# A change to a kernel

A Trainium2 kernel in raw Bass. Each change is traced through the code before it is run; then its result is given, and at the end why.

## The inputs

From the reference program:

~~~python
kernel_name = 'mk_gnn_preln_d2_gnn_r16_4d0414'
~~~

The reference program's inputs, by name, type and shape:

~~~text
x: float32 [6250, 128]
src: int32 [200000]
dst: int32 [200000]
L0_gnn_ln1_w: float32 [128]
L0_gnn_ln1_b: float32 [128]
L0_gnn_W_att: float32 [128, 130]
L0_gnn_hr_w: float32 [130, 128]
L0_gnn_hr_b: float32 [128]
L0_gnn_in_w: float32 [128]
L0_gnn_in_b: float32 [128]
L0_gnn_w1: float32 [128, 512]
L0_gnn_b1: float32 [512]
L0_gnn_w2: float32 [512, 128]
L0_gnn_b2: float32 [128]
L1_gnn_W1: float32 [128, 128]
L1_gnn_b1: float32 [128]
L1_gnn_g1: float32 [128]
L1_gnn_be1: float32 [128]
L1_gnn_W2: float32 [128, 128]
L1_gnn_b2: float32 [128]
L1_gnn_g2: float32 [128]
L1_gnn_be2: float32 [128]
L1_gnn_W3: float32 [128, 128]
L1_gnn_b3: float32 [128]
~~~

## The kernel

This version passes the check below. Parts that the changes do not touch are left out, as marked.

~~~python
import concourse.bass as bass
from concourse import mybir
from concourse.alu_op_type import AluOpType as ALU
from contextlib import ExitStack
F32 = mybir.dt.float32
BF16 = mybir.dt.bfloat16
FP16 = mybir.dt.float16
I32 = mybir.dt.int32
ACT = mybir.ActivationFunctionType
AX = mybir.AxisListType
ds = bass.ds
P = 128
D = 128
N = 6250
E = 200000
NT = -(-N // P)
NP = NT * P
N_LAST = N - (NT - 1) * P
H, DH = 10, 13
HD = H * DH
BATCH = 7
NB = NT // BATCH
BW = BATCH * D
GC = 8
GE = GC * P
NG = -(-E // GE)
# ... lines 27 to 31 left out
NA = SUB // HALF
NH = NP // HALF
SC = 2
# ... lines 35 to 45 left out
TAB = NP + P
# ... lines 47 to 49 left out
UN = 4
GRP = 512
# ... lines 52 to 58 left out
WD = 64
MID = WD // 2
WA = HD + H + 1
# ... lines 62 to 66 left out
def gnn_program(nc, t):
    out = t["out"]
    dram = lambda name, shape, dt: nc.dram_tensor(name, shape, dt).ap()
    dst_pad = dram("dst_pad", (FRONT + EX + FRONT,), I32)
    src_pad = dram("src_pad", (EX,), I32)
# ... lines 72 to 78 stand in the diff
    parts_tab = dram("parts_tab", (NP, 3 * D), BF16)
    dis_tab = dram("dis_tab", (NP,), F32)
    hnT_dram = dram("hnT_dram", (D, NP), F32)
    top = ExitStack()
    with top:
        def sb(name, shape, dt, on=top):
            return on.enter_context(nc.sbuf_tensor(name, shape, dt))
# ... lines 86 to 88 left out
        def sem(name):
            held.append(nc.alloc_semaphore(name))
            return held[-1]
# ... lines 92 to 96 left out
        ident = sb("ident", [P, P], F32)
# ... lines 98 to 108 left out
        g = dict(dst_pad=dst_pad, src_pad=src_pad, edge_key=edge_key, ft_tab=ft_tab, row_tab=row_tab,
                 agg_tab=agg_tab, edge_score=edge_score, adj=adj, hnT_dram=hnT_dram,
# ... lines 111 to 119 left out
        g["b1"], g["b2"] = spare[:, 0, 4 * D:4 * D + 4], spare[:, 0, 4 * D + 4:4 * D + 5]
        g["hr_3"] = spare[0:BATCH * R3, 2, 0:BATCH * D].rearrange("p (b d) -> p b d", d=D)
        with ExitStack() as lists:
            g["src_all"] = sb("src_all", [P, NG, GC], I32, lists)
# ... lines 124 to 130 stand in the diff
            attention(nc, t, sb, pb, sem, g)
            stage_over()
        g["hT"] = sb("hT", [D, NP], F32)
# ... lines 134 to 140 left out
            g["raw"] = sb("raw", [P, NT, WA], F32, mid)
# ... lines 142 to 148 left out
def settle(engine, steps_taken):
    engine.sem_inc(steps_taken, 1)
class Chain:
    def __init__(self, engine, semaphore, base=0):
        self.engine, self.sem, self.n, self.base = engine, semaphore, 0, base
    def __call__(self, ins):
        self.n += 1
        ins.then_inc(self.sem, 1)
        self.engine.wait_ge(self.sem, self.base + self.n)
def prelude(nc, t, sb, pb, sem, g, ln_batch):
    dst_pad, src_pad, edge_key, ft_tab, row_tab, agg_tab, hnT_dram = (g[k] for k in (
        "dst_pad", "src_pad", "edge_key", "ft_tab", "row_tab", "agg_tab", "hnT_dram"))
    x_sb, ident, ident_bf, ones, eps, irr_part, src_all, sched, shared, spots, key_cols, low_cols = (
# ... lines 162 to 171 left out
    with ExitStack() as c:
# ... lines 173 to 175 left out
        zero_f = sb("zero_f", [P, TAB // P // 10 * WA], F32, c)
# ... lines 177 to 195 left out
        bases = sb("bases", [1, NG], I32, c)
        lasts = sb("lasts", [1, NG], I32, c)
        last_f = sb("last_f", [1, NG], F32, c)
        odd = sb("odd", [1, NG + NH], F32, c)
        base_f = sb("base_f", [1, NG], F32, c)
        delta_f = sb("delta_f", [1, NG], F32, c)
# ... lines 202 to 208 stand in the diff
        start_at = sb("start_at", [P, BLOCKS], I32, c)
        key_rows = sb("key_rows", [P, BELOW, SW, 2], F32, c)
        lnx, lnh = ln_batch("na", c), ln_batch("nb", c)
        w_att = sb("w_att", [D, HD], F32, c)
# ... lines 213 to 219 left out
        base_ps = pb("base_ps", [P, 512], F32, c)
# ... lines 221 to 230 left out
        x_in = [sem(f"pr_x_in{i}") for i in range(NB)]
# ... lines 232 to 241 left out
        def wait(engine, semaphore, value):
            if value > 0:
                engine.wait_ge(semaphore, value)
        def load_edges(engine, to, src, fill, done):
            for r0, r1 in ((0, MANY), (MANY, FULL)):
                engine.dma_start(to[r0:r1, :], src[r0 * EJ:r1 * EJ].rearrange("(p j) -> p j", j=EJ)).then_inc(done, 16)
            engine.dma_start(to[FULL:FULL + 1, 0:REST], src[FULL * EJ:E].rearrange("(a j) -> a j", a=1)).then_inc(done, 16)
            engine.dma_start(to[FULL:FULL + 1, REST:EJ], fill[0:1, :]).then_inc(done, 16)
        def load_groups(engine, to, src, fill, done):
# ... lines 251 to 256 left out
            engine.dma_start(to[GH - 1:GH, 1, GREST:GE], fill[0:1, 0:GE - GREST]).then_inc(done, 16)
        @block.gpsimd
        def _(pool):
# ... lines 260 to 262 left out
            nc.gpsimd.iota(thr[:], [[HALF, NH + 1]], base=0, channel_multiplier=0,
                           allow_small_or_imprecise_dtypes=True).then_inc(s["pool_const"], 1)
            nc.gpsimd.memset(fill_neg[:], -1)
# ... lines 266 to 272 stand in the diff
                                         base=0, pattern=[[-1, P]], channel_multiplier=1))
            nc.gpsimd.iota(strip_no[:], [[KSTEP, P]], base=0, channel_multiplier=0, allow_small_or_imprecise_dtypes=True)
            nc.gpsimd.tensor_copy(ident_bf[:], ident[:]).then_inc(s["pool_const"], 1)
# ... lines 276 to 296 left out
        def _(sp):
# ... lines 298 to 304 left out
            for i in range(NB - 1):
                sp.dma_start(x_sb[:, tiles(i), :], t["x"][i * BW:(i + 1) * BW, :].rearrange("(b p) d -> p b d", p=P)
                             ).then_inc(x_in[i], 16)
            sp.dma_start(x_sb[:, (NB - 1) * BATCH:NT - 1, :], t["x"][(NB - 1) * BW:(NT - 1) * P, :]
                         .rearrange("(b p) d -> p b d", p=P)).then_inc(x_in[NB - 1], 16)
            sp.dma_start(x_sb[0:N_LAST, NT - 1, :], t["x"][(NT - 1) * P:N, :]).then_inc(x_in[NB - 1], 16)
            sp.wait_ge(s["pool_filled"], 1)
            sp.dma_start(edge_key[EP:EX, :].rearrange("(p j) k -> p (j k)", p=P),
# ... lines 313 to 320 stand in the diff
            sp.dma_start(dst_pad[FRONT:FRONT + E].rearrange("(a b) -> a b", a=16),
                         t["dst"].rearrange("(a b) -> a b", a=16)).then_inc(s["pads_out"], 16)
            sp.dma_start(src_pad[0:E].rearrange("(a b) -> a b", a=16),
                         t["src"].rearrange("(a b) -> a b", a=16)).then_inc(s["pads_out"], 16)
            tail = EX - E + FRONT
            sp.dma_start(dst_pad[FRONT + E:FRONT + EX + FRONT].rearrange("(a b) -> a b", a=16),
                         fill_no[:, 0:tail // 16]).then_inc(s["pads_out"], 16)
            sp.dma_start(src_pad[E:EX].rearrange("(a b) -> a b", a=16),
                         fill_zero[:, 0:(EX - E) // 16]).then_inc(s["pads_out"], 16)
            sp.dma_start(dst_pad[0:FRONT].rearrange("(a b) -> a b", a=1), fill_neg[:]).then_inc(s["pads_out"], 16)
            for i in range(NB):
# ... lines 332 to 334 left out
                sp.dma_start(hnT_dram[:, i * BW:(i + 1) * BW], hnT[u][:].rearrange("f b p -> f (b p)")
                             ).then_inc(hn_out[u], 16)
                sp.wait_ge(s["ft_sb"], i + 1)
                sp.dma_start(ft_tab[i * BW:(i + 1) * BW, :].rearrange("(b p) f -> p b f", p=P), ft[u][:]
                             ).then_inc(ft_out[u], 16)
                if i == 3:
                    sp.wait_ge(s["rows_made"], 1)
# ... lines 342 to 348 stand in the diff
        @block.vector
        def _(dve):
            link = Chain(dve, s["dve_chain"])
            def x_stats(i):
                dve.wait_ge(x_in[i], 16 if i < NB - 1 else 32)
# ... lines 354 to 373 left out
            def turned_features(i):
# ... lines 375 to 379 left out
                nc.vector.tensor_scalar(hnT[i % 2][:, 0:4, :].rearrange("f b p -> f (b p)"), T_ps[:, 0, :], lnw[:], lnb[:],
                                        ALU.mult, ALU.add).then_inc(s["hnT_a"], 1)
            def key_columns(b):
                m = in_block(b)
                to = key_cols[:, b * P // NA:(b * P + m) // NA].rearrange("p g a c -> p c (g a)")
# ... lines 385 to 414 left out
            def fetch_places():
# ... lines 416 to 418 left out
                nc.vector.tensor_scalar(start_at[0:NH % P, BLOCKS - 1:], cnt_ps[0:NH % P, BLOCKS - 1:BLOCKS], 2.0 * COARSE,
                                        None, ALU.mult).then_inc(s["start_at_made"], 1)
            def turned_sources():
                for n in range(4):
                    half, c0 = n // 2, 4 * (n % 2)
                    dve.wait_ge(s["turned"], n + 1)
# ... lines 425 to 467 left out
            def find_falls():
                nc.vector.tensor_tensor(falls[:, 0:EJ - 1], dst_s[:, 0:EJ - 1], dst_s[:, 1:EJ], ALU.is_gt)
                link(nc.vector.tensor_tensor(falls[:, EJ - 1:EJ], dst_s[:, EJ - 1:EJ], nxt[:], ALU.is_gt))
                nc.vector.tensor_reduce(falls_n[:], falls, AX.X, ALU.add).then_inc(s["falls_made"], 1)
            def oddities():
                spans, strips = odd[:, 0:NG], odd[:, NG:NG + NH]
                nc.vector.tensor_tensor(strips, start_f[:, 1:NH + 1], start_f[:, 0:NH], ALU.subtract)
                link(nc.vector.tensor_tensor(spans, last_f[:], base_f[:], ALU.subtract))
                nc.vector.tensor_scalar(spans, spans, float(WD - 1), None, ALU.is_gt)
# ... lines 477 to 483 stand in the diff
            link(nc.vector.memset(ones[:], 1.0))
            nc.vector.tensor_copy(ones_bf[:], ones[:]).then_inc(s["filled"], 1)
            counts()
# ... lines 487 to 518 left out
        def _(act):
# ... lines 520 to 523 left out
            with nc.allow_non_contiguous_dma(reason="first and last destination of every group, and of every row"):
                of_group = t["dst"][0:(NG - 1) * GE].rearrange("(g e) -> e g", e=GE)
                act.dma_start(lasts[0:1, 0:NG - 1], of_group[GE - 1:GE, :]).then_inc(s["ends_in"], 16)
                act.dma_start(bases[0:1, 0:NG - 1], of_group[0:1, :]).then_inc(s["ends_in"], 16)
                act.dma_start(nxt[0:FULL - 1, :], t["dst"][EJ:FULL * EJ].rearrange("(p j) -> p j", j=EJ)[:, 0:1]
                              ).then_inc(s["ends_in"], 16)
            act.dma_start(lasts[0:1, NG - 1:NG], t["dst"][E - 1:E].rearrange("(a b) -> a b", a=1)).then_inc(s["ends_in"], 16)
# ... lines 531 to 536 left out
            def root(i, ln, var, used, done):
                act.wait_ge(var, i + 1)
                wait(act, used, i)
                nc.scalar.activation(ln["sd"][:], ln["mv"][:, :, 1], ACT.Sqrt, bias=eps[:]).then_inc(done, 1)
            def rectified(i):
                act.wait_ge(s["neg1"], i + 1)
                wait(act, s["hnT_ps"], i - 2)
                for b in range(BATCH):
                    last = nc.scalar.activation(h[i % 3][:, b, :], x_sb[:, i * BATCH + b, :], ACT.Relu,
                                                bias=lnx["nb"][:, b:b + 1], scale=lnx["rs"][:, b:b + 1])
                last.then_inc(s["h"], 1)
            def normal(i):
                act.wait_ge(s["neg2"], i + 1)
                for b in range(BATCH):
                    last = nc.scalar.activation(h[i % 3][:, b, :], h[i % 3][:, b, :], ACT.Identity,
                                                bias=lnh["nb"][:, b:b + 1], scale=lnh["rs"][:, b:b + 1])
                last.then_inc(s["u"], 1)
            def turned_features(i):
# ... lines 555 to 559 left out
                nc.scalar.activation(hnT[i % 2][:, 4:7, :].rearrange("f b p -> f (b p)"), T_ps[:, 1, 0:384], ACT.Identity,
                                     bias=lnb[:], scale=lnw[:]).then_inc(s["hnT_b"], 1)
# ... lines 562 to 568 left out
            def low_columns(b):
                m = in_block(b)
                to = low_cols[:, b * P // NA:(b * P + m) // NA].rearrange("p g a c -> p c (g a)")
# ... lines 572 to 592 left out
        def _(pe):
# ... lines 594 to 601 left out
            def turn_sources(n):
                half, c0 = n // 2, 4 * (n % 2)
# ... lines 604 to 608 left out
                last.then_inc(s["turned"], 1)
# ... lines 610 to 637 left out
            def turn_keys(b):
# ... lines 639 to 641 left out
                for f in range(2):
                    for k in range(SC):
                        at = (f * SC + k) * m
# ... lines 645 to 647 left out
            for i in CYCLES:
# ... lines 649 to 654 left out
                if i == 2:
                    pe.wait_ge(s["spots_made"], 1)
                    nc.tensor.transpose(base_ps[0:5, 0:P], spot_cols[:], ident[:]).then_inc(s["spots_turned"], 1)
# ... lines 658 to 665 left out
def attention(nc, t, sb, pb, sem, g):
    ft_tab, row_tab, agg_tab, adj, sched, src_all, shared, ident, ident_bf, spots, key_cols, low_cols = (g[k] for k in (
# ... lines 668 to 674 left out
    OU = 5
    SU = 3
    LAG = 3
    QS = 2
    QC = QS * SC
    HC = GC // 2
    RS = float(DH) ** -0.5
    EX_AT = 256
    with ExitStack() as c:
# ... lines 684 to 686 left out
        fts = [sb(f"fts{u}", [P, GC, HD], F32, c) for u in range(FU)]
        ohdT = sb("ohdT", [P, UN, 512], F32, c)
        oh = sb("oh", [P, OU, HC, 2, WD], F32, c)
        prod = sb("prod", [P, GC, HD], F32, c)
        score = sb("score", [P, SU, GC * H + 1], F32, c)
# ... lines 692 to 701 stand in the diff
        lo_iota = sb("lo_iota", [P, P], FP16, c)
        ohk = sb("ohk", [P, 2, NA * SC, KEYS], BF16, c)
        ohl = sb("ohl", [P, 2, NA * SC, P], BF16, c)
# ... lines 705 to 708 left out
        ftd_ps = pb("ftd_ps", [P, 2, 512], F32, c)
        near_ps = pb("near_ps", [P, 512], F32, c)
        agg_ps = pb("agg_ps", [P, 512], F32, c)
        most_ps = pb("most_ps", [P, 512], F32, c)
# ... lines 713 to 716 left out
        win_in = [sem(f"win_in{u}") for u in range(UN)]
# ... lines 718 to 729 left out
        class Group:
            def __init__(self, n):
                self.n, self.j, self.u, self.s = n, n // UN, n % UN, n % 2
                self.f, self.o, self.c = n % FU, n % OU, n % SU
            def at(self, d):
                return Group(self.n + d)
            def exists(self):
# ... lines 737 to 744 stand in the diff
        @block.sync
        def _(sp):
            sp.wait_ge(consts, 4)
# ... lines 748 to 755 stand in the diff
                               (w2[:], t["L0_gnn_w2"].rearrange("(f p) d -> p f d", p=P))):
                    sp.dma_start(to, at).then_inc(weights_in, 16)
                with nc.allow_non_contiguous_dma(reason="a bias, one value per partition"):
# ... lines 759 to 761 left out
                for b in range(BATCH):
                    sp.dma_start(hr_3[b * R3:(b + 1) * R3 - 1, b, :], t["L0_gnn_hr_w"][P:HD, :]).then_inc(weights_in, 16)
                    sp.dma_start(hr_3[(b + 1) * R3 - 1:(b + 1) * R3, b, :],
                                 t["L0_gnn_hr_b"].rearrange("(a d) -> a d", a=1)).then_inc(weights_in, 16)
            for j in range(NG // UN):
                _, base = nc.values_load_multi_w_load_instructions(
                    sched[:, j, :], engines=[mybir.EngineType.SP], min_val=0, max_val=NP,
                    skip_runtime_bounds_check_because="node numbers, at most NP")
                for u in range(UN):
                    n = j * UN + u
                    if u % 2 == 0:
                        if j:
                            sp.wait_ge(close_done, n - UN + 2)
                        sp.dma_start(rows[0:4, u:u + 2, :], row_tab[n:n + 2].rearrange("g r e -> r g e")
                                     ).then_inc(rows_in[u // 2], 16)
                    if n >= UN:
                        sp.wait_ge(ftd_done, 4 * (n - UN) + 4)
                    sp.dma_start(win[:, u, :], ft_tab[ds(base[u], WD), :].unsqueeze(0).to_broadcast([2, WD, HD])
                                 ).then_inc(win_in[u], 16)
                    if n >= BACK:
                        store(n - BACK, base[UN + u])
                    if n == WEIGHTS_AT:
                        node_weights()
# ... lines 785 to 791 stand in the diff
        def _(pool):
            nc.gpsimd.iota(iota_sb[:, 0:KEYS], [[1, KEYS]], base=0, channel_multiplier=0,
                           allow_small_or_imprecise_dtypes=True)
            nc.gpsimd.iota(iota_sb[:, KEYS:KEYS + P], [[1, P]], base=0, channel_multiplier=0,
                           allow_small_or_imprecise_dtypes=True)
            nc.gpsimd.iota(lo_iota[:], [[1, P]], base=0, channel_multiplier=0, allow_small_or_imprecise_dtypes=True
# ... lines 798 to 809 left out
        def _(dve):
            nc.vector.memset(score[:, 0, GC * H:GC * H + 1], NEG).then_inc(consts, 1)
# ... lines 812 to 814 left out
            nc.vector.memset(fade[:], 1.0).then_inc(consts, 1)
# ... lines 816 to 822 left out
            for s in range(2):
                nc.vector.memset(terms[:, s, :, WA - 1:WA], 1.0).then_inc(consts, 1)
# ... lines 825 to 835 left out
            def key_one_hots(k, q):
                at = slice(q * QC, (q + 1) * QC)
                nc.vector.tensor_tensor(ohk[:, k.s, at, :], key_no.unsqueeze(1).to_broadcast([P, QC, KEYS]),
                                        columns(key_cols, k)[:, at].unsqueeze(2).to_broadcast([P, QC, KEYS]), ALU.is_equal
                                        ).then_inc(keys_done, 1)
            def highest(k):
                dve.wait_ge(turned, k.n + 1)
                if k.after(2):
                    dve.wait_ge(spread, k.n - 1)
                nc.vector.tensor_reduce(most[:, k.s:k.s + 1], turned_row(k), AX.X, ALU.max).then_inc(most_done, 1)
            def products(k, c0, n):
                by_half = lambda a: a.rearrange("p (a c) f -> p a c f", a=2)[:, :, c0:c0 + n, :]
                nc.vector.tensor_tensor(by_half(prod[:]), ftd_ps[:, :, 0:n * HD].rearrange("p a (c f) -> p a c f", f=HD),
                                        by_half(fts[k.f][:]), ALU.mult).then_inc(prod_done, 1)
            def first_products(k):
                dve.wait_ge(gathered[k.f], 16 * GC * (k.n // FU + 1))
                dve.wait_ge(ftd_done, 4 * k.n + 2)
                if k.after(1):
                    dve.wait_ge(score_done, k.n)
                products(k, 0, HC - 1)
            def fade_boundary(k):
# ... lines 857 to 863 stand in the diff
                if k.after(2):
                    dve.wait_ge(agg_done, k.n - 1)
                nc.vector.tensor_tensor(
                    terms[:, k.s, :, 0:HD].rearrange("p c (h d) -> p c h d", d=DH),
                    fts[k.f][:].rearrange("p c (h d) -> p c h d", d=DH),
                    most_ps[:, EX_AT:EX_AT + GC * H].rearrange("p (c h) -> p c h", h=H).unsqueeze(3)
                    .to_broadcast([P, GC, H, DH]), ALU.mult
                ).then_inc(terms_done, 1)
            def last_products(k):
# ... lines 873 to 877 left out
                nc.vector.tensor_reduce(score[:, k.c, 0:GC * H], prod[:].rearrange("p c (h d) -> p (c h) d", d=DH),
                                        AX.X, ALU.add).then_inc(score_done, 1)
                dve.wait_ge(score_done, k.n + 1)
                if k.after(SU):
                    dve.wait_ge(turned, k.n - SU + 1)
                nc.vector.tensor_reduce(score[:, k.at(1).c, GC * H:GC * H + 1],
                                        score[:, k.c, :], AX.X, ALU.max).then_inc(top_done, 1)
            def body(k):
                one, two, late = k.at(-1), k.at(-2), k.at(-LAG)
                if k.exists():
                    low_one_hots(k)
                    key_one_hots(k, 0)
                    key_one_hots(k, 1)
                    key_one_hots(k, 2)
                if one.exists():
                    first_products(one)
                if two.exists():
                    highest(two)
                if k.exists():
                    key_one_hots(k, 3)
                if late.exists():
                    weighted(late)
                    if late.after(1):
                        fade_boundary(late)
                if one.exists():
# ... lines 903 to 905 left out
        def _(act):
            act.wait_ge(iotas, 1)
            def low_distances(k):
# ... lines 909 to 911 left out
                nc.scalar.copy(low[:, k.s, :], own[:, LD:NA * SC]).then_inc(lows_done, 1)
# ... lines 913 to 924 left out
            def destination_rows(k):
                act.wait_ge(near_done, k.n + 1)
                if k.after(UN):
                    act.wait_ge(ftd_done, 4 * (k.n - UN + 1))
# ... lines 929 to 935 left out
            def numerators(k):
                act.wait_ge(spread, k.n + 1)
                nc.scalar.copy(shift[:, k.s, :], most_ps[:, P:P + 2]).then_inc(shift_done, 1)
                act.wait_ge(shift_done, k.n + 1)
                if k.after(1):
                    act.wait_ge(terms_done, k.n)
# ... lines 942 to 949 stand in the diff
                                     score[:, k.c, 0:GC * H].rearrange("p (c h) -> p c h", h=H), ACT.Exp,
                                     bias=shift[:, k.s, 0:1], scale=RS).then_inc(kept_done, 1)
# ... lines 952 to 959 stand in the diff
                               adj_ps[q % 2][:, 0:QS * KEYS].rearrange("p (a t d) -> p a t d", a=QS, d=HALF)
                               ).then_inc(strip_done, 1)
            def body(k):
                nxt, late, over = k.at(1), k.at(-LAG), k.at(-LAG - 1)
                if k.exists():
                    if k.after(2):
                        act.wait_ge(strip_out[k.s], 16 * (k.j * (UN // 2) + k.u // 2))
# ... lines 967 to 994 left out
        def _(pe):
# ... lines 996 to 1020 left out
            def destination_features(k, c0, n):
                for m in range(n):
                    for half in range(2):
                        at = slice(half * WD, (half + 1) * WD)
# ... lines 1025 to 1038 left out
            def broadcast_highest(k):
                pe.wait_ge(most_done, k.n + 1)
                if k.after(1):
                    pe.wait_ge(shift_done, k.n)
                nc.tensor.matmul(most_ps[:, P:P + 2], most[:, k.s:k.s + 1].to_broadcast([1, P]), signs[:],
                                 start=True, stop=True).then_inc(spread, 1)
            def turn_highest(k):
                pe.wait_ge(top_done, k.n + 1)
                if k.after(1):
                    pe.wait_ge(most_done, k.n)
                nc.tensor.matmul(turned_row(k), score[:, k.at(1).c, GC * H:GC * H + 1], ident[:],
                                 start=True, stop=True).then_inc(turned, 1)
# ... lines 1051 to 1058 stand in the diff
                pe.wait_ge(oh_done, k.n + 1)
                if k.after(1):
                    pe.wait_ge(res_done, k.n)
                add_terms(k, range(HC))
            def later_sums(k):
                add_terms(k, range(HC, GC - 1))
            def carried(k):
                before = k.at(-1)
                pe.wait_ge(moves_done, k.n)
                nc.tensor.matmul(agg_ps[0:1, 0:WA - 1], move[:, k.s, 0:1], res[:, before.u, 0:WA - 1],
                                 start=False, stop=False)
# ... lines 1070 to 1076 stand in the diff
                if late.exists():
                    broadcast_highest(late)
                if two.exists():
                    turn_highest(two)
                if k.exists():
# ... lines 1082 to 1107 left out
def normalise(nc, t, sb, pb, sem, g):
    agg_tab, raw, dis_col, ones, irr_part, irregular = (g[k] for k in (
        "agg_tab", "raw", "dis_col", "ones", "irr_part", "irregular"))
    with ExitStack() as c:
        z = sb("no_z", [P, BATCH, H], F32, c)
# ... lines 1113 to 1126 stand in the diff
                load(sp, k)
        @block.vector
        def _(dve):
# ... lines 1130 to 1136 stand in the diff
                nc.vector.tensor_scalar(odd[:, b, H], raw[:, b, WA - 1], 255.0, None, ALU.is_gt).then_inc(marked, 1)
                if k == 0:
                    link(nc.vector.tensor_scalar(z[:], raw[:, b, HD:HD + H], 1e-30, None, ALU.max))
                    link(nc.vector.reciprocal(z[:], z[:]))
                    link(nc.vector.tensor_tensor(raw[:, b, 0:HD].rearrange("p t (h d) -> p t h d", d=DH),
                                                 raw[:, b, 0:HD].rearrange("p t (h d) -> p t h d", d=DH),
                                                 z[:].unsqueeze(3).to_broadcast([P, BATCH, H, DH]), ALU.mult))
            dve.wait_ge(marked, 2 * NB)
            nc.vector.tensor_reduce(odd_n[:], odd[:].rearrange("p t h -> p (t h)"), AX.X, ALU.add).then_inc(odd_made, 1)
            dve.wait_ge(rooted, 1)
            nc.vector.reciprocal(dis_col[:], root[:])
            dve.wait_ge(odd_sum, 1)
            link(nc.vector.tensor_tensor(irr_part[:], irr_part[:], odd_ps[0:1, 0:1], ALU.add))
            nc.vector.tensor_scalar(irregular[:], irr_part[:], FORCE_GENERAL, None, ALU.is_gt)
        @block.scalar
# ... lines 1152 to 1159 stand in the diff
            pe.wait_ge(odd_made, 1)
            nc.tensor.matmul(odd_ps[:, 0:1], ones[:], odd_n[:], start=True, stop=True).then_inc(odd_sum, 1)
def general_attention(nc, t, sb, pb, sem, g):
    src_pad, dst_pad, ft_tab, edge_score, max_tab, acc, dis_col, ident, irregular = (g[k] for k in (
        "src_pad", "dst_pad", "ft_tab", "edge_score", "max_tab", "raw", "dis_col", "ident", "irregular"))
    W = HD + H + 1
    NCH = EP // P
    with ExitStack() as c:
# ... lines 1168 to 1173 left out
        score = sb("ga_score", [P, H], F32, c)
# ... lines 1175 to 1180 left out
        most = sb("ga_most", [P, NT, H], F32, c)
        node_no = sb("ga_node_no", [P, NT], F32, c)
        tile_no = sb("ga_tile_no", [P, NT], F32, c)
        iota = sb("ga_iota", [P, P], F32, c)
        zero = sb("ga_zero", [P, H], F32, c)
        terms = sb("ga_terms", [P, W], F32, c)
        oh = sb("ga_oh", [P, P], F32, c)
# ... lines 1188 to 1196 left out
        def wait(engine, tick, semaphore, value):
            engine.wait_ge(semaphore, value)
            settle(engine, s[tick])
        def index_loads(sp, i, done):
            sp.wait_ge(s["chunk_over"], done)
            settle(sp, s["tick_sp"])
            col = lambda a, o: a[ds(i * P + o, P)].rearrange("(p c) -> p c", c=1)
            sp.dma_start(six[:], col(src_pad, 0)).then_inc(s["idx_in"], 16)
            sp.dma_start(dix[:], col(dst_pad, FRONT)).then_inc(s["idx_in"], 16)
# ... lines 1206 to 1209 left out
        def _(sp):
            flag = sp.value_load(irregular[0:1, 0:1], min_val=0, max_val=1)
            with sp.If(flag):
                with sp.Fori(0, NCH) as i:
                    index_loads(sp, i, i + 1)
                    wait(sp, "tick_sp", s["score_made"], i + 1)
                    sp.dma_start(edge_score[ds(i * P, P), :], score[:]).then_inc(s["score_out"], 16)
                    wait(sp, "tick_sp", s["score_out"], 16 * (i + 1))
                sp.wait_ge(s["chunk_over"], NCH + 1)
                sp.dma_start(max_tab[0:NP, :].rearrange("(t p) h -> p t h", p=P), most[:]).then_inc(s["max_out"], 16)
                sp.dma_start(max_tab[NP:TAB, :], zero[:]).then_inc(s["max_out"], 16)
                sp.wait_ge(s["max_out"], 32)
                with sp.Fori(0, NCH) as i:
                    index_loads(sp, i, i + NCH + 1)
                    sp.dma_start(score[:], edge_score[ds(i * P, P), :]).then_inc(s["score_in"], 16)
# ... lines 1225 to 1243 left out
        def _(dve):
            flag = dve.value_load(irregular[0:1, 0:1], min_val=0, max_val=1)
            with dve.If(flag):
# ... lines 1247 to 1250 left out
                nc.vector.memset(most[:], NEG).then_inc(s["first"], 1)
# ... lines 1252 to 1254 left out
                with dve.Fori(0, NCH) as i:
# ... lines 1256 to 1264 left out
                    with dve.Fori(0, NT) as k:
                        link = Chain(dve, s["vch"], (i * NT + k) * 4)
                        col = spread[:].rearrange("p a b e -> p (a b) e")
# ... lines 1268 to 1276 left out
                with dve.Fori(0, NCH) as i:
# ... lines 1278 to 1280 left out
                    nc.vector.tensor_tensor(score[:], score[:], m_rows[:], ALU.subtract).then_inc(s["diff"], 1)
# ... lines 1282 to 1287 left out
                    with dve.Fori(0, NT) as k:
# ... lines 1289 to 1291 left out
                        nc.vector.tensor_scalar(oh[:], iota[:], rel[:], None, ALU.is_equal).then_inc(s["oh"], 1)
# ... lines 1293 to 1306 left out
        def _(act):
            flag = act.value_load(irregular[0:1, 0:1], min_val=0, max_val=1)
            with act.If(flag):
# ... lines 1310 to 1314 left out
                nc.scalar.activation(root[:], dis_col[:], ACT.Sqrt, bias=1.0).then_inc(s["root"], 1)
# ... lines 1316 to 1330 left out
def node_update(nc, t, sb, pb, sem, g, ln_batch):
    raw, hnT_dram, x_sb, ident, eps, hT = (g[k] for k in ("raw", "hnT_dram", "x_sb", "ident", "eps", "hT"))
# ... lines 1333 to 1339 left out
    with ExitStack() as c:
# ... lines 1341 to 1378 left out
        def _(sp):
# ... lines 1380 to 1391 left out
            with nc.allow_non_contiguous_dma(reason="vectors, one value per partition"):
                col = lambda n: t["L1_gnn_" + n].rearrange("(d a) -> d a", a=1)
# ... lines 1394 to 1487 left out
        def _(act):
# ... lines 1489 to 1504 left out
            def exp_quarter(i, f):
                act.wait_ge(s["up_ps"], 4 * i + f + 1)
                wait(act, s["uT"], 4 * i + f - 1)
                nc.scalar.activation(halves(exF[f % 2][:]), (even_ps, odd_ps)[f % 2][:, :, 0:BH], ACT.Exp,
                                     bias=b1[:, f:f + 1]).then_inc(s["exF"], 1)
# ... lines 1510 to 1560 left out
        def _(pe):
# ... lines 1562 to 1578 left out
            def project(i, tiles):
                pe.wait_ge(s["elT"], i + 1)
                pe.wait_ge(hn_in[i % 2], 16 * (i // 2 + 1))
                for b in tiles:
                    at = block_of(el_ps, b)
# ... lines 1584 to 1632 left out
def convolutions(nc, t, sb, pb, sem, g):
    (adj, x_sb, ident, ident_bf, dis_col, dis_row, eps, hT, out, src_pad, dst_pad, parts_tab, irregular) = (g[k] for k in (
        "adj", "x_sb", "ident", "ident_bf", "dis_col", "dis_row", "eps", "hT", "out", "src_pad", "dst_pad", "parts_tab",
        "irregular"))
# ... lines 1637 to 1639 left out
    with ExitStack() as c:
        parts = sb("cv_parts", [P, 3, NT, D], BF16, c)
        cnt = [g["cv_cnt0"]] + [sb(f"cv_cnt{q}", [P, SPG, CMAX * SUB], BF16, c) for q in (1, 2)]
        W, bias, gam, bet = (g[k] for k in ("cv_W", "cv_bias", "cv_gam", "cv_bet"))
        stage = [sb(f"cv_stage{u}", [D, BATCH, P], F32, c) for u in range(2)]
        hs = [sb(f"cv_hs{u}", [P, BATCH, D], F32, c) for u in range(2)]
        res = sb("cv_res", [P, BATCH, D], F32, c)
# ... lines 1647 to 1651 left out
        shift = sb("cv_shift", [D, 1], F32, c)
# ... lines 1653 to 1658 left out
        oh = sb("cv_oh", [P, P], BF16, c)
        iota = sb("cv_iota", [P, P], F32, c)
# ... lines 1661 to 1758 left out
        def _(dve):
# ... lines 1760 to 1770 left out
            for l in range(L):
# ... lines 1772 to 1792 left out
                with dve.If(flag):
# ... lines 1794 to 1808 left out
                            nc.vector.tensor_scalar(oh[:], iota[:], rel[:], None, ALU.is_equal).then_inc(s["oh"], 1)
# ... lines 1810 to 1822 left out
                    if l == L - 1:
                        def add(k, u, j, first):
# ... lines 1825 to 1838 left out
                with dve.Else():
# ... lines 1840 to 1847 left out
                    if l < L - 1:
                        with dve.Fori(0, NGR // 2) as j:
                            for u in range(2):
                                i = j * 2 + u
                                at = ds(i * GRP, GRP)
# ... lines 1853 to 1855 left out
                    else:
                        for i in range(NGR):
                            at = slice(i * GRP, (i + 1) * GRP)
# ... lines 1859 to 1883 left out
        def _(act):
            flag = act.value_load(irregular[0:1, 0:1], min_val=0, max_val=1)
            act.wait_ge(s["const"], 1)
            for l in range(L):
                act.wait_ge(s["ready"], l + 1)
                def rectify(k):
                    b0, w = TILES[k]
                    act.wait_ge(s["w_ps"], l * NW + k + 1)
                    to, at = stage[k % 2][:, 0:w, :].rearrange("f b p -> f (b p)"), hT[:, b0 * P:(b0 + w) * P]
# ... lines 1893 to 2043 left out
~~~

## The check

Each version is built for the chip and then run in the instruction-level simulator with its race detector on. The run must end, and the outputs must be finite and agree with the reference within bounds. A version can fail by a data race, a semaphore race, a deadlock, NaN or inf, wrong values, a read of memory that it has not written, or a refusal by the build. The simulator fills memory that was never written with NaN and refuses most reads of bytes that still belong to an earlier tile.

## Change 1, to the kernel above

~~~diff
--- before.py
+++ after.py
@@ -72,7 +72,7 @@
     edge_key = dram("edge_key", (EX, 2), F32)
     ft_tab = dram("ft_tab", (TAB, HD), F32)
     row_tab = dram("row_tab", (NG, 4, 512), FP16)
-    agg_tab = dram("agg_tab", (TAB, WA), F32)
+    agg_tab = dram("agg_tab", (2, TAB, WA), F32)
     edge_score = dram("edge_score", (EX, H), F32)
     adj = dram("adj", (NS, P, STRIP), BF16)
     max_tab = dram("max_tab", (TAB, H), F32)
@@ -124,7 +124,7 @@
             g["sched"] = sb("sched", [1, NG // UN, 2 * UN], I32, lists)
             g["key_cols"] = sb("key_cols", [P, NG, NA, SC], F32, lists)
             g["low_cols"] = sb("low_cols", [P, NG, NA, SC], F32, lists)
-            g["shared"] = sb("shared", [WD, NG], F32, lists)
+            g["shared"] = sb("shared", [P, NG], F32, lists)
             g["spots"] = sb("spots", [5, P], FP16, lists)
             prelude(nc, t, sb, pb, sem, g, ln_batch)
             stage_over()
@@ -202,7 +202,6 @@
         centre = sb("centre", [GH, 2], F32, c)
         group_rows = sb("group_rows", [GH, 2, 4, 512], FP16, c)
         place = sb("place", [P, 1], F32, c)
-        row_no = sb("row_no", [P, 1], F32, c)
         side = sb("side", [P, 2], F32, c)
         spot_cols = sb("spot_cols", [P, 5], F32, c)
         strip_no = sb("strip_no", [P, P], F32, c)
@@ -266,7 +265,6 @@
             nc.gpsimd.memset(pad_keys[:, :, 0], PAD_KEY)
             nc.gpsimd.memset(pad_keys[:, :, 1], 0.0)
             nc.gpsimd.memset(zero_f[:], 0.0).then_inc(s["pool_filled"], 1)
-            nc.gpsimd.iota(row_no[:], [[0, 1]], base=0, channel_multiplier=1, allow_small_or_imprecise_dtypes=True)
             nc.gpsimd.iota(place[:], [[0, 1]], base=0, channel_multiplier=1, allow_small_or_imprecise_dtypes=True)
             link(nc.gpsimd.memset(ident[:], 0.0))
             link(nc.gpsimd.affine_select(out=ident[:], in_=ident[:], compare_op=ALU.not_equal, fill=1.0,
@@ -313,8 +311,10 @@
                          pad_keys[:].rearrange("p j k -> p (j k)")).then_inc(s["keys_out"], 16)
             sp.dma_start(ft_tab[NP:TAB, :], zero_f[:, 0:HD]).then_inc(s["pads_out"], 16)
             for k in range(10):
-                sp.dma_start(agg_tab.rearrange("(p b) w -> p b w", p=P)[:, k * (TAB // P // 10):(k + 1) * (TAB // P // 10), :]
-                             .rearrange("p b w -> p (b w)"), zero_f[:]).then_inc(s["pads_out"], 16)
+                for side in range(2):
+                    sp.dma_start(agg_tab[side].rearrange("(p b) w -> p b w", p=P)
+                                 [:, k * (TAB // P // 10):(k + 1) * (TAB // P // 10), :]
+                                 .rearrange("p b w -> p (b w)"), zero_f[:]).then_inc(s["pads_out"], 16)
             sp.wait_ge(s["keys_made"], 1)
             sp.dma_start(edge_key[0:EP, :].rearrange("(p j) k -> p (j k)", p=P),
                          keys[:].rearrange("p j k -> p (j k)")).then_inc(s["keys_out"], 16)
@@ -342,7 +342,7 @@
                     sp.dma_start(row_tab.rearrange("(h g) r e -> g h (r e)", h=2),
                                  group_rows[:].rearrange("g h r e -> g h (r e)")).then_inc(s["rows_out"], 16)
             sp.wait_ge(s["rows_out"], 16)
-            sp.wait_ge(s["pads_out"], 16 * 16)
+            sp.wait_ge(s["pads_out"], 26 * 16)
             for u in range(2):
                 sp.wait_ge(hn_out[u], 16 * ((NB + 1 - u) // 2))
                 sp.wait_ge(ft_out[u], 16 * ((NB + 1 - u) // 2))
@@ -477,7 +477,7 @@
                 link(nc.vector.tensor_scalar(strips, strips, float(SW - COARSE) / COARSE, None, ALU.is_gt))
                 link(nc.vector.tensor_reduce(irr_part[:], odd[:], AX.X, ALU.add))
                 dve.wait_ge(s["base_summed"], 1)
-                nc.vector.tensor_scalar(shared[:], base_ps[0:WD, 0:NG], row_no[0:WD, :], None, ALU.is_equal)
+                nc.vector.tensor_scalar(shared[:], base_ps[:, 0:NG], float(MID), place[:], ALU.subtract, ALU.is_equal)
                 nc.vector.tensor_tensor(irr_part[:], irr_part[:], base_ps[0:1, NG:NG + 1], ALU.add)
             nc.vector.memset(x_sb[:, NT - 1, :], 0.0)
             nc.vector.memset(eps[:], EPS)
@@ -692,10 +692,10 @@
         most = sb("most", [1, 2], F32, c)
         signs = sb("signs", [1, 2], F32, c)
         shift = sb("shift", [P, 2, 2], F32, c)
-        fade = sb("fade", [WD, 2, 2], F32, c)
-        move = sb("move", [WD, 2, 2], F32, c)
+        fade = sb("fade", [P, 2, 2], F32, c)
+        move = sb("move", [P, 2, 2], F32, c)
         terms = sb("terms", [P, 2, GC, WA], F32, c)
-        res = sb("res", [WD, UN, WA], F32, c)
+        res = sb("res", [P, UN, WA], F32, c)
         iota_sb = sb("iota_sb", [P, KEYS + P], F32, c)
         own = sb("own", [SUB, NA, 2 * KEYS], BF16, c)
         own_low = sb("own_low", [SUB, 2 * P - SUB], BF16, c)
@@ -737,8 +737,10 @@
                 return 0 <= self.n < NG
             def after(self, d):
                 return self.n >= d
+        def side_of(column):
+            return agg_ps[(1 - column % 2) * WD:(2 - column % 2) * WD, 0:WA]
         def turned_row(k):
-            return agg_ps[WD:WD + 1, 0:P]
+            return most_ps[0:1, 0:P]
         def steps(body, ahead):
             for n in range(NG + ahead):
                 body(Group(n))
@@ -748,8 +750,9 @@
             def store(n, base):
                 sp.wait_ge(res_done, n + 1)
                 if n:
-                    sp.wait_ge(agg_out, 16 * n)
-                sp.dma_start(agg_tab[ds(base, WD), :], res[:, n % UN, :]).then_inc(agg_out, 16)
+                    sp.wait_ge(agg_out, 32 * n)
+                for side in range(2):
+                    sp.dma_start(agg_tab[side, ds(base, WD), :], res[side * WD:(side + 1) * WD, n % UN, :]).then_inc(agg_out, 16)
             def node_weights():
                 for to, at in ((hr_w[:], t["L0_gnn_hr_w"][0:P, :]), (w1[:], t["L0_gnn_w1"]),
                                (in_w[:], row_bc(t["L0_gnn_in_w"])), (in_b[:], row_bc(t["L0_gnn_in_b"])),
@@ -785,7 +788,7 @@
             for n in range(NG - BACK, NG):
                 store(n, sp.value_load(sched[0:1, n // UN, n % UN:n % UN + 1], min_val=0, max_val=NP))
             sp.wait_ge(weights_in, 16 * (7 + 2 * BATCH))
-            sp.wait_ge(agg_out, 16 * NG)
+            sp.wait_ge(agg_out, 32 * NG)
             for u in range(2):
                 sp.wait_ge(strip_out[u], 16 * (NG // 2))
         @block.gpsimd
@@ -857,7 +860,7 @@
                 dve.wait_ge(fade_done, k.n)
                 if k.after(3):
                     dve.wait_ge(agg_done, k.n - 1)
-                nc.vector.tensor_tensor(move[:, k.s, :], shared[:, k.n:k.n + 1].to_broadcast([WD, 2]), fade[:, k.s, :], ALU.mult
+                nc.vector.tensor_tensor(move[:, k.s, :], shared[:, k.n:k.n + 1].to_broadcast([P, 2]), fade[:, k.s, :], ALU.mult
                                         ).then_inc(moves_done, 1)
             def weighted(k):
                 dve.wait_ge(exp_done, k.n + 1)
@@ -942,8 +945,8 @@
                 nc.scalar.activation(most_ps[:, EX_AT:EX_AT + GC * H], score[:, k.c, 0:GC * H], ACT.Exp,
                                      bias=shift[:, k.s, 0:1], scale=RS).then_inc(exp_done, 1)
                 if k.after(1):
-                    nc.scalar.activation(fade[:, k.s, 0:1], shift[0:WD, k.s, 0:1], ACT.Exp,
-                                         bias=shift[0:WD, 1 - k.s, 1:2]).then_inc(fade_done, 1)
+                    nc.scalar.activation(fade[:, k.s, 0:1], shift[:, k.s, 0:1], ACT.Exp,
+                                         bias=shift[:, 1 - k.s, 1:2]).then_inc(fade_done, 1)
                 if k.after(2):
                     act.wait_ge(agg_done, k.n - 1)
                 nc.scalar.activation(terms[:, k.s, :, HD:HD + H],
@@ -952,8 +955,8 @@
             def result(k):
                 act.wait_ge(agg_done, k.n + 1)
                 if k.after(UN):
-                    act.wait_ge(agg_out, 16 * (k.n - UN + 1))
-                nc.scalar.copy(res[:, k.u, :], agg_ps[0:WD, 0:WA]).then_inc(res_done, 1)
+                    act.wait_ge(agg_out, 32 * (k.n - UN + 1))
+                nc.scalar.copy(res[:, k.u, :], agg_ps[:, 0:WA]).then_inc(res_done, 1)
             def copy_quarter(k, q):
                 act.wait_ge(adj_done, 4 * k.n + q + 1)
                 nc.scalar.copy(strip[:, k.s, :, QS * q:QS * (q + 1), :].rearrange("p t a d -> p a t d"),
@@ -1051,8 +1054,8 @@
             def add_terms(k, columns):
                 for n in columns:
                     half, col = divmod(n, HC)
-                    nc.tensor.matmul(agg_ps[0:WD, 0:WA], oh[:, k.o, col, half, :], terms[:, k.s, n, :],
-                                     start=(n == 0), stop=False)
+                    nc.tensor.matmul(side_of(n), oh[:, k.o, col, half, :], terms[:, k.s, n, :],
+                                     start=(n < 2), stop=(n == GC - 2))
             def first_sums(k):
                 pe.wait_ge(terms_done, k.n + 1)
                 pe.wait_ge(kept_done, k.n + 1)
@@ -1070,7 +1073,7 @@
                 nc.tensor.matmul(agg_ps[0:1, WA - 1:WA], move[:, k.s, 1:2], res[:, before.u, WA - 1:WA],
                                  start=False, stop=False)
             def last_sum(k):
-                nc.tensor.matmul(agg_ps[0:WD, 0:WA], oh[:, k.o, HC - 1, 1, :], terms[:, k.s, GC - 1, :],
+                nc.tensor.matmul(side_of(GC - 1), oh[:, k.o, HC - 1, 1, :], terms[:, k.s, GC - 1, :],
                                  start=False, stop=True).then_inc(agg_done, 1)
             def body(k):
                 nxt, one, two, late = k.at(1), k.at(-1), k.at(-2), k.at(-LAG)
@@ -1113,14 +1116,17 @@
         root = sb("no_root", [P, NT], F32, c)
         odd = sb("no_odd", [P, NT, H + 1], F32, c)
         odd_n = sb("no_odd_n", [P, 1], F32, c)
+        other = sb("no_other", [P, NT, WA], F32, c)
         odd_ps = pb("no_odd_ps", [P, 512], F32, c)
         raw_in = [sem(f"no_raw_in{k}") for k in range(NB)]
-        chain, marked, rooted, odd_made, odd_sum = (sem("no_" + s) for s in (
-            "chain", "marked", "rooted", "odd_made", "odd_sum"))
+        chain, joined, marked, rooted, odd_made, odd_sum = (sem("no_" + s) for s in (
+            "chain", "joined", "marked", "rooted", "odd_made", "odd_sum"))
         block = c.enter_context(nc.Block())
-        load = lambda engine, k: engine.dma_start(
-            raw[:, k * BATCH:(k + 1) * BATCH, :],
-            agg_tab[k * BW:(k + 1) * BW, :].rearrange("(b p) w -> p b w", p=P)).then_inc(raw_in[k], 16)
+        def load(engine, k):
+            for side, to in enumerate((raw, other)):
+                engine.dma_start(to[:, k * BATCH:(k + 1) * BATCH, :],
+                                 agg_tab[side, k * BW:(k + 1) * BW, :].rearrange("(b p) w -> p b w", p=P)
+                                 ).then_inc(raw_in[k], 16)
         @block.sync
         def _(sp):
             for k in range(0, NB, 2):
@@ -1130,7 +1136,9 @@
             link = Chain(dve, chain)
             for k in range(NB):
                 b = slice(k * BATCH, (k + 1) * BATCH)
-                dve.wait_ge(raw_in[k], 16)
+                dve.wait_ge(raw_in[k], 32)
+                nc.vector.tensor_tensor(raw[:, b, :], raw[:, b, :], other[:, b, :], ALU.add).then_inc(joined, 1)
+                dve.wait_ge(joined, k + 1)
                 nc.vector.scalar_tensor_tensor(odd[:, b, 0:H], raw[:, b, HD:HD + H], FAINT,
                                                raw[:, b, WA - 1:WA].to_broadcast([P, BATCH, H]), ALU.is_lt, ALU.mult
                                                ).then_inc(marked, 1)
@@ -1152,8 +1160,7 @@
         def _(act):
             for k in range(1, NB, 2):
                 load(act, k)
-            for k in range(NB):
-                act.wait_ge(raw_in[k], 16)
+            act.wait_ge(joined, NB)
             nc.scalar.activation(root[:], raw[:, :, WA - 1], ACT.Sqrt, bias=1.0).then_inc(rooted, 1)
         @block.tensor
         def _(pe):
~~~

### Trace

1. The hunks, in order:
 - `agg_tab` becomes (2, TAB, WA).
 - `shared` goes from WD to P partitions.
 - `row_no` and its iota are removed.
 - Zero fill: 20 DMAs instead of 10. The `pads_out` wait becomes 26*16.
 - `shared` is computed from `base_ps[:, 0:NG]`, MID and `place`.
 - `fade`, `move` and `res` get P partitions.
 - New `side_of`. `turned_row` moves from `agg_ps[64:65, 0:128]` to `most_ps[0:1, 0:128]`.
 - `store`: two DMAs, and `agg_out` counts in 32s.
 - `move`, the fade activation and the `result` copy use all partitions.
 - `add_terms` and `last_sum` alternate sides, with new start/stop flags.
 - `normalise`: new `other`, new semaphore `joined`, two loads per batch, an add, and a different ACT wait.

2. Zero fill. NT = 49 and TAB/P = 50, so k = 0..9 covers 5 rows per partition each and `zero_f` is 5*WA wide. `pads_out` is incremented by ft_tab (1), agg (20), dst, src, two tails and the front (5). The sum is 26, and the wait is 26*16. The old count was 1+10+5 = 16, which agrees. The loop name `side` is local to `_(sp)`, so the SBUF tensor `side` of `prelude` is hidden only there.

3. `shared`. Previously row p matched when the base difference equalled p. Now it matches when `base - 32 == place[p]`. That is right if `place` holds (p mod 64) - 32 by then. Its printed iota gives only p, and the lines that may change it are left out. The lines that write `base_ps[:, 0:NG]` on partitions 64..127 are also left out. An immediate and a [P,1] pointer are legal scalars for one `tensor_scalar`. Neither point is decided by the printed lines.

4. PSUM sums. Column 0 goes to partitions 64:128 with start. Column 1 goes to 0:64 with start. Columns 2, 4, 6 add on the upper side, with stop at 6. Columns 3, 5 and 7 (`last_sum`) add on the lower side. Could the second start erase the first sum? The Trainium skill (PSUM) states that the zero region is the bank times the quadrants written. Quadrants 2,3 and 0,1 are disjoint, so both sums survive. A 64-row output at partition 64 is a legal column position. `agg_done` sits on column 7, and matmuls complete in program order, so column 6 has landed too.

5. Carry. `move` [128,1] and `res[:, before.u, :]` contract over 128 partitions. Row d of both sides of the previous window is added to lower row 0. The upper table's shared row then keeps only the new window's part, while the lower one holds the carried part, and their sum is the old value. `res` is fully written by `nc.scalar.copy(res[:, k.u, :], agg_ps[:, 0:WA])`. `fade` is memset to 1.0 on all rows, and `shift` is written on all rows from `most_ps[:, P:P+2]`. `first_sums` waits `res_done >= k.n` before both sides restart. This closes.

6. `store`. For n = 0 there is no wait and 32 increments. For n = 1 the wait is 32, for n = 100 it is 3200, and the final wait is 32*196 = 6272. Each is the full total of every earlier store, so partial completions of two DMAs cannot stand in for one another. `result(k)` waits 32*(n-3), which is stores 0..n-4 complete, the last reader of slot n%4. Overlapping windows in DRAM stay serialised. The highest row is NP+63, below TAB = NP+128.

7. `turned_row`, plain bytes. Columns 0:128 of `most_ps` do not overlap 128:130 or 256:336. The next turn waits `most_done >= k.n`, so the previous row has been read. Its start clears only written-bits, and the other matmul printed on this bank also has start=True. Values are sound.

8. `turned_row`, bank. Does anything keep the engines apart on bank `most_ps`, quadrant 0? PE body(k) begins with `broadcast_highest(late)` and then `turn_highest(two)`. Take k = 10. PE runs broadcast(7), which increments `spread` to 8, and then turn(8), waiting `top_done >= 9` and `most_done >= 8`. Both are DVE counts: `highest(7)` and `last_products(8)`, both in DVE body(9). Neither involves ACT.
 On `spread >= 8`, ACT runs numerators(7): it reads `most_ps[:, P:P+2]`, then writes `most_ps[:, 256:336]`. Both touch quadrant 0. turn(8) waits for neither `shift_done` 8 nor `exp_done` 8. By these waits alone, PE's write of `most_ps[0:1, 0:128]` and ACT's read and write are unordered.

9. The same for DVE against ACT. `highest(8)` in DVE body(10) waits `turned >= 9` and `spread >= 7`, then reads `most_ps[0:1, 0:128]`. ACT's exponent write of group 7 needs `spread >= 8`, `shift_done >= 8` and `terms_done >= 7`. No wait joins the two. DVE reaches `weighted(7)`, which waits `exp_done >= 8`, only after `highest(8)`. So DVE's read and ACT's write may overlap on the bank and quadrant.

10. Did the old placement have the same overlap? The old row lay at partition 64 of `agg_ps`, quadrant 2, while ACT's `result` read only 0:64 and the sums wrote only 0:64. The skill (PSUM) says different quadrants of one bank may be used together, while PE write, ACT and DVE pairs on one bank and quadrant collide even at disjoint columns. The old placement kept to that rule and the new one does not. Where the sums of group k-3 stand inside PE body is left out, so the order of broadcast(8) against exp(7) is not settled. turn(8), however, stands directly behind broadcast(7), and none of the waits named in step 8 lies between it and ACT's work on group 7.

11. Other accesses to `agg_ps`: ACT's `result` now reads quadrants 2,3, which PE rewrites only behind the `res_done` wait of `first_sums`. The turned row no longer lies there. This closes.

12. `normalise`. `raw_in[k]` receives two DMAs of 16, and the wait is 32, the full total. `other` and `raw` are both loaded before the add. `joined` is waited to k+1 before DVE reads the sum. ACT waits `joined >= NB` = 7, then reads column WA-1. DVE's division at k = 0 touches columns 0:HD only. `marked` still reaches 2*NB.

13. Space: `other` adds 49*141*4 = 27,636 bytes per partition in `normalise`. `x_sb` and `hT` take 25,088 each and `raw` 27,636. The rest cannot be totalled from the printed lines, but these four come to 105,448 bytes, well under about 208 KiB.

14. Weighing. Counts, carry, flags and DRAM order hold. The one printed violation is step 9: DVE and ACT share bank `most_ps`, quadrant 0, without an ordering wait, recurring in every steady-state group. It is reported if the detector works by bank and quadrant, and goes unseen if it compares only bytes. The hidden writers of `place` and `base_ps` are a smaller risk. The forecast is a PSUM bank conflict, with a pass nearly as likely.

Verdict before the run: it fails with a data race (chance of passing: 47 in 100).

### Result

The version failed with a data race.

~~~text
PsumBankConflict: PSUM bank conflict (core 0): Activation READ(most_ps) and the earlier DVE READ(most_ps) both use PSUM bank 7, partitions 0-31, and nothing orders them: the earlier instruction is DVE instruction #372 and engine Activation is only synchronized with DVE instructions through #368.
Prior Instruction I-11202 : DVE TensorReduce wait:S[at_turned]>=2 out=[dt.float32@most_set+1:[[2, 1], [1, 1]]] in=[dt.float32@most_ps_set:[[512, 1], [1, 128]]] op=AluOpType.max axis=AxisListType.X  update:S[at_most_done]++1
Current Instruction I-16546 : ACT TensorCopy wait:S[at_spread]>=1 out=[dt.float32@shift_set:[[4, 128], [1, 2]]] in=[dt.float32@most_ps_set+128:[[512, 128], [1, 2]]]  update:S[at_shift_done]++1
~~~

## Trying a fix

Step 9 found it: DVE `highest(1)` (`turned` >= 2) and ACT `numerators(0)` (`spread` >= 1) both read `most_ps`, partitions 0-31, unordered. Turning and `highest` must follow `weighted` of the preceding group; a bare `exp_done` wait in `turn_highest` might deadlock against left-out ACT order.

~~~diff
--- before.py
+++ after.py
@@ -886,4 +886,6 @@
                 nc.vector.tensor_reduce(score[:, k.at(1).c, GC * H:GC * H + 1],
                                         score[:, k.c, :], AX.X, ALU.max).then_inc(top_done, 1)
+                if k.after(1):
+                    highest(k.at(-1))
             def body(k):
                 one, two, late = k.at(-1), k.at(-2), k.at(-LAG)
@@ -895,6 +897,4 @@
                 if one.exists():
                     first_products(one)
-                if two.exists():
-                    highest(two)
                 if k.exists():
                     key_one_hots(k, 3)
@@ -903,4 +903,6 @@
                     if late.after(1):
                         fade_boundary(late)
+                if two.exists() and not one.exists():
+                    highest(two)
                 if one.exists():
                     last_products(one)
@@ -1076,9 +1078,11 @@
                 nc.tensor.matmul(side_of(GC - 1), oh[:, k.o, HC - 1, 1, :], terms[:, k.s, GC - 1, :],
                                  start=False, stop=True).then_inc(agg_done, 1)
+                if k.at(1).exists():
+                    turn_highest(k.at(1))
             def body(k):
                 nxt, one, two, late = k.at(1), k.at(-1), k.at(-2), k.at(-LAG)
                 if late.exists():
                     broadcast_highest(late)
-                if two.exists():
+                if two.n == 0:
                     turn_highest(two)
                 if k.exists():
~~~

`turn_highest(k+1)` now follows `first_sums(k)`, whose `terms_done` wait covers ACT's accesses and DVE's read for group k. `highest(k+1)` follows the turn, and the next broadcast waits `most_done`. Every group is still turned once and the counts stay. The main risks are a left-out caller placing `last_sum` in another cycle, a wait that relied on the old order, and the hidden writers of `place` and `base_ps`. A pass is more likely than not. Chance of passing: 76 in 100.

The patched version passed the check.

The run confirms that every `most_ps` access is ordered in the simulator; the patched version was not run on a chip. The patch cures the fault without a new wait and keeps the change whole. It gives up the overlap of `highest` with ACT's exponents of the preceding group; `highest` and `weighted` both run on DVE, where only their order changes. That `last_sum` runs once per group, at a fitting place, was a guess at left-out lines. So was the deadlock risk of a bare `exp_done` wait, which no run tested.

## Why change 1 failed

The rule, from the message and the Trainium skill's page on PSUM, is that two engines' accesses to one bank and quadrant must be ordered, reads against reads included, whatever their columns. Before the change the row lay in `agg_ps` partition 64, quadrant 2, while `result` read 0:64. A chip is exposed too: the page measured ACT and DVE reads colliding, with wrong data and an error.

The trace in hindsight. The forecast was right. Steps 8 to 10 decided it; step 9 has the reported engines and the same kind of DVE read, with ACT's exponent write of a later group, while the message names ACT's shift copy at the start. Step 8 is false in "Neither involves ACT": DVE body(9) runs `weighted(6)`, which waits `exp_done >= 7`, ahead of `last_products(8)`. That reaches group 6 only. The PE against ACT pair of step 8 was not reported; the patched version orders it too, since each turn now follows the `terms_done` wait of the preceding group. The result settles step 14's doubt: for two engines' accesses to PSUM the checker compares bank and partitions, whatever their columns. Step 3 rested on left-out lines; the patched version keeps its lines and passes the simulator.

To carry over. When a PSUM scratch row moves to free columns of another bank, list every engine that touches that bank and quadrant, reads included, and find a wait that orders each pair; disjoint columns do not help.
